# A change to a kernel

A Trainium2 kernel in raw Bass. Each change is traced through the code before it is run; then its result is given, and at the end why.

## The inputs

From the reference program:

~~~python
kernel_name = 'mk_perceiver_d2_seqx_r8_67aae6'
~~~

The reference program's inputs, by name, type and shape:

~~~text
x: float32 [1, 64, 128]
ctx_1024: float32 [1, 6272, 128]
mask_SxS2_ik0: int32 [64, 6272]
L0_xattn_W_q: float32 [128, 1024]
L0_xattn_W_k: float32 [128, 1024]
L0_xattn_W_v: float32 [128, 1024]
L0_xattn_W_o: float32 [1024, 128]
L0_attn_qkv: float32 [384, 128]
L0_attn_wo: float32 [128, 128]
L0_ffn_router_w: float32 [8, 128]
L0_ffn_gate_w: float32 [8, 512, 128]
L0_ffn_up_w: float32 [8, 512, 128]
L0_ffn_down_w: float32 [8, 128, 512]
L1_xattn_Wq: float32 [128, 1024]
L1_xattn_Wk: float32 [128, 1024]
L1_xattn_Wv: float32 [128, 1024]
L1_xattn_Wo: float32 [1024, 128]
L1_xattn_bo: float32 [128]
L1_attn_Wq: float32 [128, 128]
L1_attn_Wk: float32 [128, 128]
L1_attn_Wv: float32 [128, 128]
L1_attn_Wb: float32 [128, 4]
L1_attn_conv_w_q: float32 [128, 4]
L1_attn_conv_w_k: float32 [128, 4]
L1_attn_conv_w_v: float32 [128, 4]
L1_attn_fir_short_w: float32 [4, 32, 5]
L1_attn_fir_long_w: float32 [4, 32, 64]
L1_attn_mlp_w1: float32 [144, 128]
L1_attn_mlp_b1: float32 [128]
L1_attn_mlp_w2: float32 [128, 4]
L1_attn_mlp_b2: float32 [4]
L1_attn_logit_temp: float32 [1]
L1_attn_conv_res_logit: float32 [4]
L1_attn_rms_w: float32 [32]
L1_attn_Wo: float32 [128, 128]
L1_ffn_W_in: float32 [128, 512]
L1_ffn_b_in: float32 [512]
L1_ffn_W_out: float32 [512, 128]
L1_ffn_b_out: float32 [128]
~~~

## The kernel

This version passes the check below. Parts that the changes do not touch are left out, as marked.

~~~python
from contextlib import ExitStack
from functools import partial
import numpy as np
import concourse.bass as bass
from concourse import mybir
P = 128
S = 64
D = 128
H = 16
DK = 64
PAIRS = H // 2
NK = 6272
# ... lines 13 to 15 left out
CK = TC * P
HALF = CK // 2
RT = H * S // P
EXPERTS = 8
FF = 512
FT = FF // P
PIECE = EXPERTS * FF // 2
AH, AD = 16, 8
DH, DD = 4, 32
# ... lines 25 to 33 stand in the diff
MASK_SLOTS = 6
NEVER = -1e30
LN_EPS = 1e-5
# ... lines 37 to 40 left out
PROB_LOG = float(np.log(PROB_SCALE))
STEPS = CH * RT
BUFS, HALF_BUFS = 4, 5
PV_LAG, ADD_LAG = 5, 6
POOL_FROM = 4
TURN_BANKS, PV_BANKS = (4, 5), (6, 7)
# ... lines 47 to 49 left out
AX = mybir.AxisListType.X
F32 = mybir.dt.float32
BF16 = mybir.dt.bfloat16
F16 = mybir.dt.float16
I32 = mybir.dt.int32
U32 = mybir.dt.uint32
# ... lines 56 to 62 stand in the diff
    _at += _width
CONST_W = _at
PARAM = {}
_at = 0
for _name, _width in [("b1", 1), ("b_in", FT), ("rms_w", D), ("bo", D), ("b_out", D), ("b2", 4), ("temp", 1),
                      ("res", 2), ("wb", D), ("w2", 4), ("router", EXPERTS)]:
    PARAM[_name] = (_at, _at + _width)
    _at += _width
PARAM_W = _at
def constants():
    t = np.zeros((P, CONST_W), np.float32)
    def put(name, value):
        a, b = CONST[name]
        t[:, a:b] = value
    p = np.arange(P)[:, None]
    tok = p % S
    put("ident", np.eye(P))
    put("ones", 1.0)
# ... lines 81 to 87 stand in the diff
    ang = tok.astype(np.float32) * inv[None]
    put("cos", np.concatenate([np.cos(ang), np.cos(ang)], 1))
    put("sin", np.concatenate([-np.sin(ang), np.sin(ang)], 1))
    put("head32", p // DD == np.arange(DH)[None])
    put("iota8", np.arange(EXPERTS)[None])
    put("power", -0.5)
    put("tiny", 1e-12)
    put("w1scale", np.where(p % 4 == 3, 1.0, 1.0 / DD))
    return t
def level_masks():
    t = np.zeros((P, LEVELS, S), np.float32)
    u, at = np.arange(P)[:, None] % S, np.arange(S)[None]
# ... lines 100 to 102 left out
def build(nc, dram):
    with ExitStack() as ctx:
        def sb(name, shape, dt=F32):
            return ctx.enter_context(nc.sbuf_tensor(name, shape, dt))
        sems = {}
        def sem(name):
            if name not in sems:
                sems[name] = ctx.enter_context(nc.semaphore(name))
            return sems[name]
        ps = ctx.enter_context(nc.psum_tensor("ps", [P, 8, 512], F32))
# ... lines 113 to 123 left out
        g_scale = sb("g_scale", [P, 2])
# ... lines 125 to 132 left out
        w_qk = (w_qT, wkT)
# ... lines 134 to 142 left out
        win = sb("win", [P, FT, D])
        wout = sb("wout", [P, FT, D])
        def C(name, rows=slice(0, P)):
            return cst[rows, CONST[name][0]:CONST[name][1]]
        def W(name, rows=slice(0, P)):
            return par[rows, PARAM[name][0]:PARAM[name][1]]
        ident = C("ident")
# ... lines 150 to 161 left out
        xnT = sb("xnT", [P, P])
        GT_parts = sb("GT_parts", [P, 2, RT * P], F16)
        probs = sb("probs", [P, 4, CK])
# ... lines 165 to 175 left out
        UT = sb("UT", [P, RT, P])
        def mask_raw(c):
            if c < MASK_SLOTS:
                return moe[:, NK + c * CK:NK + (c + 1) * CK].bitcast(I32)
            return UT[:].rearrange("p r c -> p (r c)")[:, 0:CK].bitcast(I32)
# ... lines 181 to 189 stand in the diff
        ssum = sb("ssum", [P, 8])
# ... lines 191 to 197 stand in the diff
        top8 = sb("top8", [P, 8])
        topi = sb("topi", [P, 8], U32)
# ... lines 200 to 226 left out
        X = late(P, 2, DD + S)
# ... lines 228 to 256 left out
        qs = sb("qs", [P, 3])
        xq = late(P, P)
# ... lines 259 to 266 stand in the diff
        D_DVE = {"sq": 1, "r": 2, "khat": 3, "kbeta": 4, "qhat": 5, "bm": 6}
        D_EARLY = {"res": 1, "w1": 2}
# ... lines 269 to 273 left out
        WEIGHTS_AT = {24: ("in1", w_qT, "wqT1"), 27: ("in1", wkT[:], "wkT1"), 30: ("out0", wv[:], "wv0"),
                      33: ("out0", wo[:], "wo0"), 36: ("ffn", win[:], "win"), 38: ("ffn", wout[:], "wout"),
# ... lines 276 to 284 left out
        def lower_of(L, n):
            side = on_vector(L, n)
            before = sum(not on_pe(l, m) and on_vector(l, m) == side for l, m in steps_to(L, n))
            return sem("lower_dve" if side else "lower_pool"), before + 1
# ... lines 289 to 296 left out
        def turned(L, n, ago=0):
            k = dma_index(L, n) - ago
            return sem(f"turned{k % HALF_BUFS}"), 16 * (k // HALF_BUFS + 1)
        @block.sync
        def _(sp):
            def load(name, dst, src):
                sp.dma_start(dst, dram[src]).then_inc(sem("ld_" + name), 16)
# ... lines 304 to 317 left out
            def turn(L, n):
# ... lines 319 to 323 left out
                sp.dma_start_transpose(probsT_parts[:, n % BUFS, :, :].rearrange("p h (k r) -> p (h k) r", r=P),
                                       halves_of(L, n).rearrange("p h k -> p (h k)")).then_inc(turned(L, n)[0], 16)
# ... lines 326 to 334 left out
            for n in range(STEPS):
# ... lines 336 to 338 left out
                if n in WEIGHTS_AT:
                    name, t, src = WEIGHTS_AT[n]
# ... lines 341 to 357 left out
        def flash_pe(pe, L):
            base = L * STEPS
            def score(n):
                c, r, b = n // RT, n % RT, n % 2
# ... lines 362 to 368 stand in the diff
                    for g_part, c_part in ((0, 0), (0, 1), (1, 0)):
                        keys = 2 * c * CK + c_part * CK + at
                        ins = pe.matmul(ps[:, 2 * b + h, 0:width], GT_parts[:, g_part, r * P:(r + 1) * P],
# ... lines 372 to 385 left out
            def pv(n):
                c, b, bank = n // RT, n % BUFS, PV_BANKS[n % len(PV_BANKS)]
# ... lines 388 to 394 left out
                else:
                    pe.wait_ge(*turned(L, n))
                for p_part, c_part in ((0, 0), (0, 1), (1, 0)):
                    for k in range(TC):
                        at = 2 * c * CK + c_part * CK + k * D
                        ins = pe.matmul(ps[:, bank, 0:D], probsT_parts[:, b, p_part, k * P:(k + 1) * P],
# ... lines 401 to 407 stand in the diff
                    score(i + 2)
                if 1 <= i < STEPS - 2 and on_pe(L, i - 1):
# ... lines 410 to 420 left out
        def flash_act(act, L):
            base = L * STEPS
            def exps(n):
                if n >= RT:
                    act.wait_ge(sem("negmax_ready"), base + n + 1)
                    act.activation(alpha[:, n:n + 1], negmax[:, n:n + 1], ACT.Exp,
                                   bias=negmax[:, n + RT:n + RT + 1], scale=-1.0)
                act.wait_ge(sem("shifted"), base + n + 1)
                act.activation(probs[:, n % BUFS, :], probs[:, n % BUFS, :], ACT.Exp, bias=shifted[:, n:n + 1],
                               scale=-1.0, accum_out=chunksum[:, n:n + 1]).then_inc(sem("exp_done"), 1)
            def upper(n):
                act.wait_ge(sem("exp_done"), base + n + 1)
                if dma_index(L, n) >= HALF_BUFS:
                    act.wait_ge(*turned(L, n, HALF_BUFS))
                act.copy(halves_of(L, n)[:, 0, :], probs[:, n % BUFS, :]).then_inc(sem("upper_done"), 1)
            def turned_upper(n):
# ... lines 437 to 440 left out
                act.copy(probsT_parts[:, n % BUFS, 0, 0:4 * P], ps[:, turn_banks(n)[0], :]).then_inc(sem("p_upper"), 1)
# ... lines 442 to 453 left out
        def lower(eng, L, n):
            eng.wait_ge(sem("upper_done"), dma_index(L, n) + 1)
            eng.tensor_tensor(halves_of(L, n)[:, 1, :], probs[:, n % BUFS, :], halves_of(L, n)[:, 0, :],
                              ALU.subtract).then_inc(lower_of(L, n)[0], 1)
        def flash_dve(dve, L, aside={}):
            base = L * STEPS
            def maximum(n):
# ... lines 461 to 476 left out
                dve.tensor_tensor_reduce(out=probs[:, n % BUFS, :], in0=scored, in1=added,
                                         scale=descale[:, L:L + 1], scalar=negmax[:, n:n + 1], op0=ALU.add,
# ... lines 479 to 552 left out
        def scale_g_dve(dve, seq, L):
# ... lines 554 to 556 left out
            dve.tensor_scalar(g_scale[:, L:L + 1], b[:, 4:5], ch_back[:], HALF_SCALE, ALU.mult,
                              ALU.mult).then_inc(sem("g_scale"), 1)
            dve.wait_ge(sem("g_scale"), L + 1)
            return b[:, 4:5]
        def descale_dve(dve, seq, L, kappa):
            seq(dve.reciprocal(descale[:, L:L + 1], kappa))
            seq(dve.tensor_scalar(descale[:, L:L + 1], descale[:, L:L + 1], -(DK ** -0.5), None, ALU.mult))
        def bound_pool(pool, L):
            pool.wait_ge(sem("bound"), L + 1)
            pool.tensor_tensor(bound[:, L, 4:5], bound[:, L, 3:4], C("power"), ALU.pow).then_inc(sem("bound_root"), 1)
        def norm_dve(dve, seq, i):
# ... lines 568 to 571 left out
            dve.tensor_scalar(xn[:], x[:], mv[:, 0:1], rstd[:], ALU.subtract, ALU.mult).then_inc(sem("ln_xn"), 1)
# ... lines 573 to 576 left out
            dve.tensor_copy(xnT[:], ps[:, 7, 0:P]).then_inc(sem("ln_xnT"), 1)
            dve.wait_ge(sem("ln_xnT"), i + 1)
        def norm_pool(pool, i):
            pool.wait_ge(sem("ln_var"), i + 1)
            pool.tensor_tensor(rstd[:], veps[:], C("power"), ALU.pow).then_inc(sem("ln_rstd"), 1)
        def stay_warm(pe, bank, k):
            for _ in range(k):
                pe.matmul(ps[:, bank, 0:P], ident, ident, start=True, stop=True)
        def norm_pe(pe, i):
# ... lines 586 to 588 left out
            pe.transpose(ps[:, 7, 0:P], xn[:], ident).then_inc(sem("ln_turned"), 1)
            stay_warm(pe, 2, 2)
        def fold_q_pe(pe, i, src):
            if i == 0:
                for j in range(PAIRS):
                    ins = pe.matmul(ps[:, j // 4, j % 4 * S:(j % 4 + 1) * S], wq[:, j * P:(j + 1) * P], src[:, 0:S],
                                    start=True, stop=True)
                ins.then_inc(sem("q_ready"), 1)
                stay_warm(pe, 6, 5)
                pe.wait_ge(sem("q_copied"), 2)
                for swap in range(2):
                    for k in range(PAIRS // 2):
                        for par_ in range(2):
                            rows, half = slice(par_ * DK, (par_ + 1) * DK), par_ ^ swap
                            j, col = 4 * half + k, k * P + par_ * S
                            ins = pe.matmul(ps[:, 4 + half, col:col + S], wkT[rows, j, :], QT[rows, j, :],
                                            start=True, stop=True)
                            if swap == 0 and k == PAIRS // 2 - 1:
                                ins.then_inc(sem("q_ready"), 1)
                    if swap == 0:
                        pe.wait_ge(sem("q_ready"), 3)
                ins.then_inc(sem("g_ready"), 2)
                stay_warm(pe, 6, 5)
                pe.wait_ge(sem("squares"), 2)
                pe.matmul(ps[:, 7, 2 * D:2 * D + 3], C("ones"), squares[:, 0:3], start=True,
# ... lines 614 to 626 stand in the diff
                    rows = slice(par_ * DK, (par_ + 1) * DK)
                    ins = pe.matmul(ps[:, QK_BANKS[par_][j // 4], j % 4 * D:(j % 4 + 1) * D], w_qT[rows, j, :],
                                    wkT[rows, j, :], start=True, stop=True)
            ins.then_inc(sem("w_folded"), 1)
        def fold_weights_act(act):
            act.wait_ge(sem("w_folded"), 1)
            for par_ in range(2):
                for half in range(2):
                    act.copy(w_qk[par_][:, 4 * half:4 * half + 4, :].rearrange("p j d -> p (j d)"),
                             ps[:, QK_BANKS[par_][half], :]).then_inc(sem("w_qk_ready"), 1)
        def fold_q_dve(dve, seq, i):
            if i == 0:
# ... lines 639 to 645 left out
                bound_dve(dve, seq, 0, ps[:, 7, 2 * D:2 * D + 3])
                ctxT_first_dve(dve, 0)
# ... lines 648 to 669 stand in the diff
                           accum_out=ch_amax[:, c:c + 1]).then_inc(sem("ch_max"), 1)
        def fold_q_act(act, i):
            if i == 0:
                loaded(act, "in0")
                act.activation(scrap[:, 0:PAIRS * D], wkT[:].rearrange("p j d -> p (j d)"), ACT.Square,
# ... lines 675 to 677 left out
                act.copy(QT[:, 4:8, :].rearrange("p j s -> p (j s)"), ps[:, 1, 0:4 * S]).then_inc(
                    sem("q_copied"), 1)
                act.wait_ge(sem("q_copied"), 2)
                act.activation(scrap[:, PAIRS * D:PAIRS * D + PAIRS * S], QT.rearrange("p j s -> p (j s)"), ACT.Square,
                               accum_out=squares[:, 1:2]).then_inc(sem("squares"), 1)
                channel_sum_act(act, 4)
# ... lines 684 to 690 stand in the diff
            act.wait_ge(sem("g_scale"), i + 1)
            act.activation(GT_parts[:, 0, 4 * P:8 * P], ps[:, 5, :], ACT.Copy,
                           scale=g_scale[:, i:i + 1]).then_inc(sem("g_upper"), 1)
        def project_pe(pe, L, i):
            for j in range(PAIRS):
# ... lines 696 to 727 left out
        def project_act(act, i):
            act.wait_ge(sem("o_ready"), 2 * i + 2)
            act.copy(*output_half(1)).then_inc(sem("o_copied_act"), 1)
        def turn_u_pe(pe, L, tiles):
            for r in tiles:
                pe.wait_ge(sem("u_scaled"), L * RT + r + 1)
                bank = 0 if r == RT - 1 else 4 + r // 4
                col = 0 if r == RT - 1 else r % 4 * P
# ... lines 736 to 742 left out
        def turn_u_act(act, L):
            def scale(r):
                act.wait_ge(sem("den_inverted"), L * RT + r + 1)
                act.wait_ge(sem("u_added"), L * STEPS + (CH - 1) * RT + r + 1)
                act.activation(U[:, r, :], U[:, r, :], ACT.Copy, scale=rden[:, r:r + 1]).then_inc(sem("u_scaled"), 1)
            def copy(half, a, b):
                act.wait_ge(sem("u_turned"), 3 * L + half + 1)
                act.activation(UT[:, a:b, :].rearrange("p r c -> p (r c)"), ps[:, 4 + half, 0:(b - a) * P], ACT.Copy,
                               scale=u_back[:]).then_inc(sem("ut_copied"), 1)
# ... lines 752 to 759 left out
        def _(pe):
# ... lines 761 to 769 left out
            pe.wait_ge(sem("g_copied"), 1)
# ... lines 771 to 779 left out
            pe.wait_ge(sem("w_qk_ready"), 2)
            pe.matmul(ps[:, 0, 0:2 * D], xnT[:], a_w[:, 0:2 * D], start=True, stop=True)
            pe.matmul(ps[:, 1, 0:D], xnT[:], a_w[:, 2 * D:3 * D], start=True, stop=True).then_inc(sem("a_given"), 1)
            stay_warm(pe, 6, 6)
            pe.wait_ge(sem("a_made"), A_MADE["rotated"])
            pe.transpose(ps[:, 2, 0:P], qk[:, 0:D], ident)
# ... lines 786 to 811 stand in the diff
            norm_pe(pe, 2)
            pe.wait_ge(sem("ln_xnT"), 3)
            loaded(pe, "par", "experts")
            pe.matmul(ps[:, 0, 0:EXPERTS], xnT[:], W("router"), start=True, stop=True).then_inc(sem("m_logits"), 1)
            def gate_up(e):
                if e >= 4:
                    pe.wait_ge(sem("m_h"), e - 3)
                for i, w in enumerate((gateT, upT)):
                    for f in range(FT):
                        for side in range(2):
                            at = (e * FT + f) * P + side * S
                            col = (i * FT + f) * S
# ... lines 824 to 847 left out
            stay_warm(pe, 4, 4)
            pe.wait_ge(sem("m_summed"), 1)
# ... lines 850 to 857 stand in the diff
            project_pe(pe, 1, 1)
            stay_warm(pe, 6, 3)
            pe.wait_ge(sem("o1_ready"), 1)
            pe.transpose(ps[:, 7, 0:P], o1, ident).then_inc(sem("o1_turned"), 1)
            stay_warm(pe, 6, 2)
# ... lines 863 to 869 stand in the diff
                ins = pe.matmul(ps[:, 3, r * S:(r + 1) * S], GT[:, r, :], o1T[:, 0:S], start=True, stop=True)
            ins.then_inc(sem("b_scores"), 1)
            pe.wait_ge(sem("f_wq"), 2)
            for f in range(FT):
                ins = pe.transpose(ps[:, 5, f * P:(f + 1) * P], wqi[:, f, :], ident)
            ins.then_inc(sem("f_wturned"), 1)
            stay_warm(pe, 6, 14)
# ... lines 877 to 884 left out
            for jj in range(2):
                rows = slice(jj * S, (jj + 1) * S)
# ... lines 887 to 892 left out
            def conv(i, bank, col):
                for k in range(TAPS):
                    for side in range(2):
                        rows = slice(side * S, (side + 1) * S)
# ... lines 897 to 899 left out
            def fir(first, last):
                for k in range(first, last):
                    for side in range(2):
                        rows = slice(side * S, (side + 1) * S)
# ... lines 904 to 906 left out
            def by_head(bank, left, right):
                for h in range(DH):
                    dims, side = slice(h * DD, (h + 1) * DD), h // 2
# ... lines 910 to 912 left out
            def hop_y(level):
                for a in range(2):
                    for side in range(2):
                        rows = slice(side * S, (side + 1) * S)
# ... lines 917 to 919 left out
            def hop_x(level, right, width):
                for a in range(2):
                    for side in range(2):
                        rows = slice(side * S, (side + 1) * S)
# ... lines 924 to 928 left out
            for side in range(2):
                rows = slice(side * S, (side + 1) * S)
# ... lines 931 to 934 left out
            pe.matmul(ps[:, 2, 0:2 * S], C("block32"), sq, start=True, stop=True).then_inc(sem("d_given"), 1)
            pe.wait_ge(sem("d_act"), D_ACT["v"])
            loaded(pe, "fir")
            for side in range(2):
                rows = slice(side * S, (side + 1) * S)
                pe.matmul(ps[rows, 6, 0:S], vpad[rows, FIR_L - 1:], ident[rows, rows], start=True, stop=True)
            for k in range(FIR_S):
                for side in range(2):
                    rows = slice(side * S, (side + 1) * S)
                    at = FIR_L - FIR_S + k
# ... lines 945 to 948 left out
            for side in range(2):
                rows = slice(side * S, (side + 1) * S)
# ... lines 951 to 972 left out
            for a in range(2):
                for side in range(2):
                    rows = slice(side * S, (side + 1) * S)
# ... lines 976 to 997 left out
            for side in range(2):
                rows = slice(side * S, (side + 1) * S)
# ... lines 1000 to 1005 left out
            for i in range(2):
                pe.wait_ge(sem("f_amx"), i + 1)
                pe.transpose(ps[0:1, 1, 0:P], amx[:], ident).then_inc(sem("f_amxT"), 1)
# ... lines 1009 to 1023 left out
        def _(pool):
            steps = [0]
            def pseq(ins):
# ... lines 1027 to 1032 stand in the diff
            pool.memset(negmax[:, 0:RT], 3e38).then_inc(sem("cleared"), 1)
            pool.memset(ch_amax[:, CH:CH + 1], 1e-20)
            pool.memset(zero[:], 0.0).then_inc(sem("zeroed"), 1)
# ... lines 1036 to 1047 left out
            def ctxT_lower(c):
                pool.tensor_tensor(ctxT_parts[:, (2 * c + 1) * CK:(2 * c + 2) * CK], ctxT_raw[:, c * CK:(c + 1) * CK],
                                   ctxT_parts[:, 2 * c * CK:(2 * c + 1) * CK], ALU.subtract).then_inc(
# ... lines 1051 to 1069 left out
            def quantise_weights(k, stage):
# ... lines 1071 to 1075 left out
                elif stage == 1:
                    pseq(pool.tensor_scalar(q, q, ROUND, ROUND, ALU.add, ALU.subtract))
                elif stage == 2:
                    pseq(pool.tensor_scalar(q, q, -128.0, 127.0, ALU.max, ALU.min))
                else:
                    pool.tensor_tensor(q, q, back, ALU.mult).then_inc(sem("f_wq"), 1)
# ... lines 1082 to 1088 stand in the diff
                    bound_pool(pool, 1)
                norm_pool(pool, i)
                if i == 3:
                    pool.wait_ge(sem("m_down"), EXPERTS // 2)
                    for n in range(STEPS):
# ... lines 1094 to 1097 left out
                        if n == 30:
                            pool.tensor_copy(LT.rearrange("p l a t -> p (l a) t"),
                                             C("pairs")[:, 0:S].unsqueeze(1).broadcast_to([P, 2 * LEVELS, S])).then_inc(
# ... lines 1101 to 1103 left out
                    pool.tensor_tensor(conv_w, conv_w, d_w[:, 0:3 * D].rearrange("p (i d) -> p i d", i=3).unsqueeze(
                        2).broadcast_to([P, 3, TAPS, D]), ALU.mult).then_inc(sem("d_convw"), 1)
# ... lines 1106 to 1109 left out
        def _(act):
            steps = [0]
            def seq(ins):
                steps[0] += 1
                ins.then_inc(sem("act_step"), 1)
                act.wait_ge(sem("act_step"), steps[0])
# ... lines 1116 to 1122 left out
            fold_weights_act(act)
            act.wait_ge(sem("w_qk_ready"), 4)
# ... lines 1125 to 1134 stand in the diff
            act.activation(tmpp[:, 2:3], tmpp[:, 1:2], ACT.Ln, bias=1.0).then_inc(sem("d_ln"), 1)
            act.wait_ge(sem("m_nlog"), 1)
            act.activation(eprob[:], ps[:, 0, 0:EXPERTS], ACT.Exp, bias=nlog[:]).then_inc(sem("m_exp"), 1)
# ... lines 1138 to 1142 left out
            act.activation(sres[:, 1, :], W("res"), ACT.Exp, scale=-1.0).then_inc(sem("d_early"), 1)
            loaded(act, "delta")
            act.activation(w1s[:], w1s[:], ACT.Copy, scale=C("w1scale", slice(0, 16))).then_inc(sem("d_early"), 1)
# ... lines 1146 to 1151 left out
            act.activation(sm, sm2, ACT.Exp, scale=DK ** -0.5).then_inc(sem("b_exp"), 1)
            act.wait_ge(sem("b_pturned"), 1)
            act.copy(PT.rearrange("p j c -> p (j c)"), ps[:, 4, :]).then_inc(sem("b_pcopied"), 1)
# ... lines 1155 to 1164 left out
            act.activation(tb, ps[:, 1, S:2 * S], ACT.Tanh, scale=0.5).then_inc(sem("d_act"), 1)
            act.wait_ge(sem("d_given"), D_GIVEN["norm"])
            act.activation(rn.rearrange("p a t -> p (a t)"), ps[:, 2, 0:2 * S], ACT.Sqrt,
                           bias=C("tiny")).then_inc(sem("d_act"), 1)
# ... lines 1169 to 1171 left out
            act.copy(X[:, :, DD:], ps[:, 0:2, 0:S]).then_inc(sem("d_x"), 1)
            for level in range(LEVELS - 2):
                act.wait_ge(sem("d_hop"), 2 * level + 2)
                act.copy(X.rearrange("p a c -> p (a c)"), ps[:, 0, 0:2 * (DD + S)]).then_inc(sem("d_x"), 1)
            act.wait_ge(sem("d_hop"), 2 * LEVELS - 2)
            act.copy(w.rearrange("p a c -> p (a c)"), ps[:, 0, 0:2 * DD]).then_inc(sem("d_x"), 1)
# ... lines 1178 to 1180 left out
            act.copy(u_s.rearrange("p a c -> p (a c)"), ps[:, 0, 0:2 * DD]).then_inc(sem("d_x"), 1)
# ... lines 1182 to 1187 left out
            act.activation(hg.rearrange("p h t -> p (h t)"), ps[:, 4, 0:DH * S], ACT.Gelu,
                           bias=W("b1")).then_inc(sem("d_gelu"), 1)
            act.wait_ge(sem("d_gshift"), 1)
            act.activation(gsm, gsm, ACT.Exp, scale=rtemp[:]).then_inc(sem("d_gexp"), 1)
            for f in range(FT):
                if f == 0:
                    act.wait_ge(sem("f_hidden"), 1)
                ins = act.activation(hid[:, f, :], ps[:, 3, f * S:(f + 1) * S], ACT.Gelu,
                                     bias=par[:, PARAM["b_in"][0] + f:PARAM["b_in"][0] + f + 1])
            ins.then_inc(sem("f_gelu"), 1)
        @block.vector
        def _(dve):
            steps = [0]
            def seq(ins):
                steps[0] += 1
                ins.then_inc(sem("dve_step"), 1)
                dve.wait_ge(sem("dve_step"), steps[0])
# ... lines 1205 to 1213 left out
            dve.wait_ge(sem("a_given"), A_GIVEN["qkv"])
            heads = ps[:, 0, 0:2 * D].rearrange("p (h d) -> p h d", d=AD)
            r1, r2 = rot1.rearrange("p (h d) -> p h d", d=AD), rot2.rearrange("p (h d) -> p h d", d=AD)
            hd = AD // 2
            dve.tensor_tensor(r1, heads, C("cos").unsqueeze(1).broadcast_to([P, 2 * AH, AD]), ALU.mult)
            dve.tensor_tensor(r2[:, :, 0:hd], heads[:, :, hd:AD],
                              C("sin")[:, 0:hd].unsqueeze(1).broadcast_to([P, 2 * AH, hd]), ALU.mult)
# ... lines 1221 to 1253 stand in the diff
            dve.wait_ge(sem("m_logits"), 1)
            dve.tensor_reduce(nlog[:], ps[:, 0, 0:EXPERTS], AX, ALU.max, negate=True).then_inc(sem("m_nlog"), 1)
# ... lines 1256 to 1259 left out
            for k in range(2):
                dve.tensor_scalar(chosen[:, k, :], C("iota8"), topf[:, k:k + 1], None, ALU.is_equal)
# ... lines 1262 to 1290 left out
            seq(dve.tensor_scalar(pair_coef[:, 0, :], sides[:, 0, :], C("half")[:, 0:1], None, ALU.mult))
            seq(dve.scalar_tensor_tensor(pair_coef[:, 1, :], sides[:, 1, :], C("half")[:, 1:2], pair_coef[:, 0, :],
                                         ALU.mult, ALU.add))
# ... lines 1294 to 1307 left out
            def keep_o1():
                seq(dve.tensor_tensor(o1, xn[:], W("bo"), ALU.add))
                seq(dve.tensor_tensor(x[:], x[:], W("bo"), ALU.add))
            def weight_max(i, w):
                loaded(dve, "ffn")
                seq(dve.tensor_reduce(wamx[:, i * FT:(i + 1) * FT], w[:], AX, ALU.max, apply_absolute_value=True))
            def weight_scales():
# ... lines 1315 to 1317 left out
                dve.reciprocal(wsc[:, 1, :], wsc[:, 0, :]).then_inc(sem("f_scales"), 1)
            def residual_gate():
                dve.wait_ge(sem("d_early"), D_EARLY["res"])
                seq(dve.tensor_scalar(sres[:, 1, :], sres[:, 1, :], 1.0, None, ALU.add))
                seq(dve.reciprocal(sres[:, 2, :], sres[:, 1, :]))
            def temperature():
                dve.wait_ge(sem("d_ln"), 1)
                seq(dve.scalar_tensor_tensor(tmpp[:, 3:4], W("temp"), 0.0, tmpp[:, 2:3], ALU.max, ALU.add))
                seq(dve.tensor_scalar(tmpp[:, 3:4], tmpp[:, 3:4], 1e-6, None, ALU.add))
# ... lines 1327 to 1333 stand in the diff
            dve.tensor_tensor(o1, o1, ps[:, 3, 0:D], ALU.add).then_inc(sem("o1_ready"), 1)
            dve.wait_ge(sem("o1_turned"), 1)
# ... lines 1336 to 1338 left out
            sc = ps[:, 3, :].rearrange("p (h t) -> p h t", h=8)
            seq(dve.tensor_reduce(smx[:], sc, AX, ALU.max))
            dve.tensor_tensor(sm2, sc, smx[:].unsqueeze(2).broadcast_to([P, 8, S]),
                              ALU.subtract).then_inc(sem("b_shifted"), 1)
# ... lines 1343 to 1387 left out
            def square_sums(b, i):
                dve.wait_ge(sem("d_squares"), i)
                dve.tensor_reduce(stat(b, 3), heads_of(sqs, b), AX, ALU.add).then_inc(sem("d_l2"), 1)
# ... lines 1391 to 1399 left out
            dve.tensor_tensor(Bm, ps[:, 3:5, 0:S], C("upto").unsqueeze(1).broadcast_to([P, 2, S]),
                              ALU.mult).then_inc(sem("d_dve"), 1)
# ... lines 1402 to 1479 left out
def kernel(**inputs):
# ... lines 1481 to 1483 left out
    def rows(name, width):
        return np.broadcast_to(a[name].reshape(1, width), (P, width))
    par = {
        "b1": a["L1_attn_mlp_b1"].reshape(D, 1), "b_in": a["L1_ffn_b_in"].reshape(FT, P).T,
        "rms_w": np.tile(rows("L1_attn_rms_w", DD), (1, DH)), "bo": rows("L1_xattn_bo", D),
# ... lines 1489 to 1492 left out
    def tiles(w):
# ... lines 1494 to 1516 left out
        "win": tiles(a["L1_ffn_W_in"].T), "wout": tiles(a["L1_ffn_W_out"]),
# ... lines 1518 to 1537 left out
~~~

## The check

Each version is built for the chip and then run in the instruction-level simulator with its race detector on. The run must end, and the outputs must be finite and agree with the reference within bounds. A version can fail by a data race, a semaphore race, a deadlock, NaN or inf, wrong values, a read of memory that it has not written, or a refusal by the build. The simulator fills memory that was never written with NaN and refuses most reads of bytes that still belong to an earlier tile.

## Change 1, to the kernel above

~~~diff
--- before.py
+++ after.py
@@ -25,9 +25,10 @@
 FIR_S, FIR_L, TAPS = 5, 64, 4
 LEVELS = 6
 BRANCHES = [3, 0, 2, 1]
+G_READY, G_COPIED = {0: 1, 1: 3, 2: 6}, {0: 1, 1: 3, 2: 6}
 QK_BANKS = ((0, 1), (4, 5))
 GATE_BANKS, DOWN_BANKS = (2, 3, 4, 5), (6, 7, 0, 1)
-WARM = [0, 2, 6, 6, 6, 6]
+WARM = [0, 0, 6, 6, 6, 6]
 FIR_AT = (18, 22, 27, 32, 37, 42, 47, 50)
 FLOOR = 0.08
 MASKED = -1e20
@@ -56,7 +57,7 @@
 F32R = mybir.dt.float32r
 CONST = {}
 _at = 0
-for _name, _width in [("ident", P), ("ones", P), ("block32", P), ("later", S), ("upto", S), ("head8", AH),
+for _name, _width in [("ident", P), ("ones", P), ("block32", P), ("later", S), ("upto", S), ("head8", DH),
                       ("half", 2), ("pairs", P), ("cos", AD), ("sin", AD), ("head32", DH), ("iota8", EXPERTS),
                       ("power", 1), ("tiny", 1), ("w1scale", 1)]:
     CONST[_name] = (_at, _at + _width)
@@ -81,7 +82,7 @@
     put("block32", p // DD == np.arange(P)[None] // DD)
     put("later", np.arange(S)[None] > tok)
     put("upto", tok <= np.arange(S)[None])
-    put("head8", p // AD == np.arange(AH)[None])
+    put("head8", (p % DD // AD == np.arange(DH)[None]) * AD ** -0.5)
     put("half", p // S == np.arange(2)[None])
     put("pairs", p % S == np.arange(P)[None] % S)
     inv = (1.0 / 10000.0 ** (np.arange(0, AD, 2, dtype=np.float32) / AD)).astype(np.float32)
@@ -181,9 +182,9 @@
         OT = sb("OT", [P, PAIRS, 2, S])
         QT = OT[:, 0:4, :, :].rearrange("p j a s -> p (j a) s")
         qk = probsT[:, 1, 0:2 * D]
-        vblk = sb("vblk", [P, PAIRS, 2, AD])
+        vblk = sb("vblk", [P, PAIRS, 2, 2 * AD])
         aqT = probsT[:, 1, 2 * D:3 * D]
-        kexp = UT[:].rearrange("p r (a t) -> p (r a) t", a=2)
+        kexp = UT[:].rearrange("p r (a t) -> p (r a) t", a=2)[:, 0:DH, :]
         sm = probs[:, 0, 0:8 * S].rearrange("p (h t) -> p h t", h=8)
         sm2 = probs[:, 1, 0:8 * S].rearrange("p (h t) -> p h t", h=8)
         smx = sb("smx", [P, 8])
@@ -191,7 +192,6 @@
         PT = probsT[:, 0, 0:4 * P].rearrange("p (j c) -> p j c", j=4)
         rot1 = PT[:, 0:2, :].rearrange("p a b -> p (a b)")
         rot2 = PT[:, 2:4, :].rearrange("p a b -> p (a b)")
-        o_s = sb("o_s", [S, D])
         oT = sb("oT", [P, 2, S])
         nlog = sb("nlog", [P, 1])
         eprob = sb("eprob", [P, EXPERTS])
@@ -259,8 +259,8 @@
         hid = late(P, FT, S)
         out_s = late(S, D)
         block = ctx.enter_context(nc.Block())
-        A_MADE = {"rotated": 1, "kexp": 2, "probs": 3, "ocopied": 4, "oT": 5}
-        A_GIVEN = {"qkv": 1, "turned": 2, "scores": 3, "pturned": 4, "out": 5, "oturned": 6, "y": 7}
+        A_MADE = {"rotated": 1, "kexp": 2, "oT": 3}
+        A_GIVEN = {"qkv": 1, "turned": 2, "scores": 3, "pturned": 5, "out": 7, "y": 8}
         D_GIVEN = {"qk": 1, "v": 2, "norm": 3, "short": 4, "vb": 5, "a": 6, "gram": 7, "b": 8, "u": 9, "o": 10, "long": 11,
                    "sturned": 12, "hidden": 13, "gate": 14, "mturned": 15, "y": 16}
         D_ACT = {"qk": 1, "v": 2, "tanh": 3, "root": 4}
@@ -362,7 +362,7 @@
                 if n >= 2:
                     pe.wait_ge(sem("negmax_ready"), base + n - 1)
                 if n == RT // 2:
-                    pe.wait_ge(sem("g_copied"), 2 * L + 2)
+                    pe.wait_ge(sem("g_copied"), G_COPIED[L + 1] - 1)
                 if r == 0 and L == 0:
                     pe.wait_ge(sem("ctxT_ready"), c + 1)
                 for h, (at, width) in enumerate(((0, 4 * P), (4 * P, CK - 4 * P))):
@@ -401,7 +401,13 @@
                                         ctxN_parts[:, at:at + D], start=(p_part == 0 and c_part == 0 and k == 0),
                                         stop=(p_part == 1 and k == TC - 1))
                 ins.then_inc(sem("pv_done"), 1)
+            if L == 1:
+                fold_half_pe(pe, 1, xnT, 0)
+                pe.wait_ge(sem("g_copied"), G_COPIED[1])
             score(0)
+            if L == 1:
+                fold_half_pe(pe, 1, xnT, 1)
+                pe.wait_ge(sem("g_copied"), G_COPIED[1] + 1)
             score(1)
             for i in range(STEPS + PV_LAG):
                 if i + 2 < STEPS:
@@ -614,13 +620,18 @@
                           stop=True).then_inc(sem("bound_summed"), 1)
                 return
             for half in range(2):
-                for k in range(PAIRS // 2):
-                    for par_ in range(2):
-                        for side in range(2):
-                            rows, col = slice(side * S, (side + 1) * S), k * P + par_ * S
-                            ins = pe.matmul(ps[rows, 4 + half, col:col + S], w_qk[par_][:, 4 * half + k, rows],
-                                            src[:, 0:S], start=True, stop=True)
-                ins.then_inc(sem("g_ready"), 1)
+                fold_half_pe(pe, i, src, half)
+        def fold_half_pe(pe, i, src, half):
+            for k in range(PAIRS // 2):
+                bank = 6 if i == 1 and half == k == 0 else 4 + half
+                for par_ in range(2):
+                    for side in range(2):
+                        rows, col = slice(side * S, (side + 1) * S), k * P + par_ * S
+                        ins = pe.matmul(ps[rows, bank, col:col + S], w_qk[par_][:, 4 * half + k, rows], src[:, 0:S],
+                                        start=True, stop=True)
+                if bank == 6:
+                    ins.then_inc(sem("g_ready"), 1)
+            ins.then_inc(sem("g_ready"), 1)
         def fold_weights_pe(pe):
             for j in range(PAIRS):
                 for par_ in range(2):
@@ -648,22 +659,30 @@
                 ctxT_first_dve(dve, 1)
             if i < 2:
                 kappa = scale_g_dve(dve, seq, i)
-            dve.wait_ge(sem("g_ready"), 2 * i + 1)
+            dve.wait_ge(sem("g_ready"), G_READY[i])
+            if i == 1:
+                for tiles, bank in ((slice(0, P), 6), (slice(P, 4 * P), 4)):
+                    dve.wait_ge(sem("g_ready"), G_READY[1] + (bank == 4))
+                    seq(dve.tensor_scalar(GT_parts[:, 0, tiles], ps[:, bank, tiles], g_scale[:, 1:2], None, ALU.mult))
+                    g_lower_dve(dve, 1, tiles, bank)
+                    if bank == 6:
+                        descale_dve(dve, seq, 1, kappa)
+                return
             if i == 2:
                 dve.tensor_copy(GT[:, 0:4, :].rearrange("p r c -> p (r c)"), ps[:, 4, :]).then_inc(
                     sem("g_copied"), 1)
                 return
             seq(dve.tensor_scalar(GT_parts[:, 0, 0:4 * P], ps[:, 4, :], g_scale[:, i:i + 1], None, ALU.mult))
-            g_lower_dve(dve, i, 0)
+            g_lower_dve(dve, i, slice(0, 4 * P), 4)
             descale_dve(dve, seq, i, kappa)
-            if i == 0:
-                g_lower_dve(dve, i, 1)
-        def g_lower_dve(dve, i, half):
-            if half == 1:
+            g_lower_dve(dve, i, slice(4 * P, 8 * P), 5)
+        def g_lower_dve(dve, i, cols, bank):
+            if bank == 5:
                 dve.wait_ge(sem("g_upper"), i + 1)
-            cols = slice(half * 4 * P, (half + 1) * 4 * P)
-            dve.scalar_tensor_tensor(GT_parts[:, 1, cols], ps[:, 4 + half, :], g_scale[:, i:i + 1],
-                                     GT_parts[:, 0, cols], ALU.mult, ALU.subtract).then_inc(sem("g_copied"), 1)
+            at = cols.start % (4 * P)
+            dve.scalar_tensor_tensor(GT_parts[:, 1, cols], ps[:, bank, at:at + cols.stop - cols.start],
+                                     g_scale[:, i:i + 1], GT_parts[:, 0, cols], ALU.mult,
+                                     ALU.subtract).then_inc(sem("g_copied"), 1)
         def channel_sum_act(act, c):
             act.wait_ge(sem(f"ld_ctxT{c}"), 16)
             act.activation(probs[:, c // 4, :], ctxT_raw[:, c * CK:(c + 1) * CK], ACT.Abs,
@@ -684,7 +703,7 @@
                 act.wait_ge(sem("ch_scale"), 1)
                 act.activation(ctxT_parts[:, 0:CK], ctxT_raw[:, 0:CK], ACT.Copy,
                                scale=ch_scale[:]).then_inc(sem("ctxT_upper"), 1)
-            act.wait_ge(sem("g_ready"), 2 * i + 2)
+            act.wait_ge(sem("g_ready"), G_READY[i] + (2 if i == 1 else 1))
             if i == 2:
                 act.copy(GT[:, 4:8, :].rearrange("p r c -> p (r c)"), ps[:, 5, :]).then_inc(sem("g_upper"), 1)
                 return
@@ -786,26 +805,30 @@
             pe.transpose(ps[:, 2, P:2 * P], qk[:, D:2 * D], ident).then_inc(sem("a_given"), 1)
             stay_warm(pe, 6, 6)
             pe.wait_ge(sem("a_made"), A_MADE["kexp"])
-            for hh in range(2):
-                ins = pe.matmul(ps[hh * S:(hh + 1) * S, 3, :], aqT[:, hh * S:(hh + 1) * S],
-                                kexp[:, 8 * hh:8 * hh + 8, :], start=True, stop=True)
+            pe.wait_ge(sem("w_qk_ready"), 4)
+            for half in range(2):
+                for hh in range(2):
+                    dims = slice((2 * hh + half) * DD, (2 * hh + half + 1) * DD)
+                    ins = pe.matmul(ps[hh * S:(hh + 1) * S, 3 + half, 0:4 * S], aqT[dims, 0:S], kexp[dims, :, :],
+                                    start=True, stop=True)
+                ins.then_inc(sem("a_given"), 1)
+            stay_warm(pe, 6, 22)
+            for half in range(2):
+                pe.wait_ge(sem("a_probs"), half + 1)
+                for k in range(2):
+                    j = 2 * half + k
+                    ins = pe.transpose(ps[:, half, k * P:(k + 1) * P], sm[:, 2 * j:2 * j + 2, :].rearrange("p a t -> p (a t)"),
+                                       ident)
+                ins.then_inc(sem("a_given"), 1)
+            for half in range(2):
+                pe.wait_ge(sem("a_pcopied"), half + 1)
+                for q in (half, 2 + half):
+                    for r in range(2):
+                        pr = 2 * q + r
+                        hh, j = pr // 4, pr % 4
+                        ins = pe.matmul(ps[q * DD:(q + 1) * DD, 5, 0:S], vblk[:, pr, :, :].rearrange("p r c -> p (r c)"),
+                                        PT[:, j, hh * S:(hh + 1) * S], start=(r == 0), stop=(r == 1))
             ins.then_inc(sem("a_given"), 1)
-            stay_warm(pe, 6, 24)
-            pe.wait_ge(sem("a_made"), A_MADE["probs"])
-            for j in range(4):
-                ins = pe.transpose(ps[:, 4, j * P:(j + 1) * P], sm[:, 2 * j:2 * j + 2, :].rearrange("p a t -> p (a t)"),
-                                   ident)
-            ins.then_inc(sem("a_given"), 1)
-            stay_warm(pe, 6, 4)
-            pe.wait_ge(sem("a_pcopied"), 1)
-            for hh in range(2):
-                for j in range(4):
-                    pr = 4 * hh + j
-                    ins = pe.matmul(ps[0:S, 5, pr * 16:(pr + 1) * 16], PT[:, j, hh * S:(hh + 1) * S],
-                                    vblk[:, pr, :, :].rearrange("p a d -> p (a d)"), start=True, stop=True)
-            ins.then_inc(sem("a_given"), 1)
-            pe.wait_ge(sem("a_made"), A_MADE["ocopied"])
-            pe.transpose(ps[:, 6, 0:S], o_s[:], C("ident", slice(0, S))[:, 0:S]).then_inc(sem("a_given"), 1)
             pe.wait_ge(sem("a_made"), A_MADE["oT"])
             pe.matmul(ps[:, 5, 128:256], oT[:].rearrange("p a s -> p (a s)"), a_w[:, 3 * D:4 * D],
                       start=True, stop=True).then_inc(sem("a_given"), 1)
@@ -850,8 +873,6 @@
             pe.matmul(ps[:, 3, 0:D], C("pairs"), xn[:], start=True, stop=True).then_inc(sem("m_paired"), 1)
             norm_pe(pe, 3)
             pe.wait_ge(sem("ln_xnT"), 4)
-            fold_q_pe(pe, 1, xnT)
-            pe.wait_ge(sem("g_copied"), 3)
             flash_pe(pe, 1)
             turn_u_pe(pe, 1, range(4, RT - 1))
             loaded(pe, "out1")
@@ -863,7 +884,7 @@
             pe.wait_ge(sem("o1T_ready"), 1)
             fold_q_pe(pe, 2, o1T)
             stay_warm(pe, 6, 1)
-            pe.wait_ge(sem("g_copied"), 5)
+            pe.wait_ge(sem("g_copied"), G_COPIED[2])
             for r in range(RT):
                 if r == RT // 2:
                     pe.wait_ge(sem("g_upper"), 3)
@@ -1027,6 +1048,7 @@
                 steps[0] += 1
                 ins.then_inc(sem("pool_step"), 1)
                 pool.wait_ge(sem("pool_step"), steps[0])
+            pool.memset(vblk[:], 0.0).then_inc(sem("vblk_cleared"), 1)
             pool.memset(alpha[:, 0:RT], 0.0)
             pool.memset(den[:], 0.0).then_inc(sem("cleared"), 1)
             pool.memset(U[:], 0.0).then_inc(sem("cleared"), 1)
@@ -1082,7 +1104,7 @@
             for i in range(1, 5):
                 if i == 2:
                     pool.wait_ge(sem("u_turned"), 3)
-                    pool.wait_ge(sem("a_shifted"), 1)
+                    pool.wait_ge(sem("a_max"), 2)
                     pool.memset(den[:], 0.0).then_inc(sem("cleared"), 1)
                     pool.memset(U[:], 0.0).then_inc(sem("cleared"), 1)
                 if i == 3:
@@ -1125,10 +1147,16 @@
             seq(act.activation(scrap[:, 0:PAIRS * D], wq[:], ACT.Square, accum_out=squares[:, 3:4]))
             act.activation(scrap[:, 0:PAIRS * D], wkT[:].rearrange("p j d -> p (j d)"), ACT.Square,
                            accum_out=squares[:, 4:5]).then_inc(sem("squares"), 1)
-            act.wait_ge(sem("a_shifted"), 1)
-            act.activation(sm, sm2, ACT.Exp, scale=float(1.0 / np.sqrt(AD))).then_inc(sem("a_exp"), 1)
-            act.wait_ge(sem("a_given"), A_GIVEN["pturned"])
-            act.copy(PT.rearrange("p j c -> p (j c)"), ps[:, 4, :]).then_inc(sem("a_pcopied"), 1)
+            for half in range(2):
+                act.wait_ge(sem("a_max"), half + 1)
+                for k in range(4):
+                    r = 4 * half + k
+                    ins = act.activation(sm[:, r, :], sm2[:, r, :], ACT.Exp, bias=smx[:, r:r + 1])
+                ins.then_inc(sem("a_exp"), 1)
+            for half in range(2):
+                act.wait_ge(sem("a_given"), A_GIVEN["pturned"] + half)
+                act.copy(PT[:, 2 * half:2 * half + 2, :].rearrange("p j c -> p (j c)"),
+                         ps[:, half, 0:2 * P]).then_inc(sem("a_pcopied"), 1)
             loaded(act, "par")
             seq(act.activation(tmpp[:, 0:1], W("temp"), ACT.Abs))
             seq(act.activation(tmpp[:, 1:2], tmpp[:, 0:1], ACT.Exp, scale=-1.0))
@@ -1221,33 +1249,39 @@
             seq(dve.tensor_tensor(r2[:, :, hd:AD], heads[:, :, 0:hd],
                                   C("sin")[:, hd:AD].unsqueeze(1).broadcast_to([P, 2 * AH, hd]), ALU.mult))
             dve.tensor_tensor(qk, rot1, rot2, ALU.add).then_inc(sem("a_made"), 1)
-            seq(dve.tensor_tensor(vblk[:], ps[:, 1, 0:D].rearrange("p (j a d) -> p j a d", j=PAIRS, a=2),
-                                  C("half").unsqueeze(1).unsqueeze(3).broadcast_to([P, PAIRS, 2, AD]), ALU.mult))
+            dve.wait_ge(sem("vblk_cleared"), 1)
+            for r in range(2):
+                ins = dve.tensor_tensor(vblk[:, r::2, r, :].rearrange("p q (a d) -> p q a d", a=2),
+                                        ps[:, 1, 0:D].rearrange("p (q r a d) -> p q r a d", q=4, r=2, a=2)[:, :, r],
+                                        C("half").unsqueeze(1).unsqueeze(3).broadcast_to([P, 4, 2, AD]), ALU.mult)
+            seq(ins)
             dve.wait_ge(sem("a_given"), A_GIVEN["turned"])
             dve.tensor_copy(aqT, ps[:, 2, 0:P])
-            dve.tensor_tensor(kexp, ps[:, 2, P:P + S].unsqueeze(1).broadcast_to([P, AH, S]),
-                              C("head8").unsqueeze(2).broadcast_to([P, AH, S]), ALU.mult).then_inc(sem("a_made"), 1)
-            dve.wait_ge(sem("a_given"), A_GIVEN["scores"])
-            sc = ps[:, 3, :].rearrange("p (h t) -> p h t", h=8)
-            seq(dve.scalar_tensor_tensor(sm, sc, 0.0, C("later").unsqueeze(1).broadcast_to([P, 8, S]),
-                                         ALU.is_equal, ALU.max))
-            seq(dve.scalar_tensor_tensor(sm2, sm, NEVER, sc, ALU.mult, ALU.add))
-            def shift(name):
-                seq(dve.tensor_reduce(smx[:], sm2, AX, ALU.max))
-                dve.tensor_tensor(sm2, sm2, smx[:].unsqueeze(2).broadcast_to([P, 8, S]),
-                                  ALU.subtract).then_inc(sem(name), 1)
+            dve.tensor_tensor(kexp, ps[:, 2, P:P + S].unsqueeze(1).broadcast_to([P, DH, S]),
+                              C("head8").unsqueeze(2).broadcast_to([P, DH, S]), ALU.mult).then_inc(sem("a_made"), 1)
             def normalise(exp_name, name):
                 dve.wait_ge(sem(exp_name), 1)
                 seq(dve.tensor_reduce(ssum[:], sm, AX, ALU.add))
                 seq(dve.reciprocal(smx[:], ssum[:]))
                 dve.tensor_tensor(sm, sm, smx[:].unsqueeze(2).broadcast_to([P, 8, S]),
                                   ALU.mult).then_inc(sem(name), 1)
-            shift("a_shifted")
-            normalise("a_exp", "a_made")
+            for half in range(2):
+                rs = slice(4 * half, 4 * half + 4)
+                dve.wait_ge(sem("a_given"), A_GIVEN["scores"] + half)
+                sc = ps[:, 3 + half, 0:4 * S].rearrange("p (h t) -> p h t", h=4)
+                seq(dve.scalar_tensor_tensor(sm[:, rs, :], sc, 0.0, C("later").unsqueeze(1).broadcast_to([P, 4, S]),
+                                             ALU.is_equal, ALU.max))
+                seq(dve.scalar_tensor_tensor(sm2[:, rs, :], sm[:, rs, :], NEVER, sc, ALU.mult, ALU.add))
+                dve.tensor_reduce(smx[:, rs], sm2[:, rs, :], AX, ALU.max, negate=True).then_inc(sem("a_max"), 1)
+            for half in range(2):
+                rs = slice(4 * half, 4 * half + 4)
+                dve.wait_ge(sem("a_exp"), half + 1)
+                seq(dve.tensor_reduce(ssum[:, rs], sm[:, rs, :], AX, ALU.add))
+                seq(dve.reciprocal(ssum[:, rs], ssum[:, rs]))
+                dve.tensor_tensor(sm[:, rs, :], sm[:, rs, :], ssum[:, rs].unsqueeze(2).broadcast_to([P, 4, S]),
+                                  ALU.mult).then_inc(sem("a_probs"), 1)
             dve.wait_ge(sem("a_given"), A_GIVEN["out"])
-            dve.tensor_copy(o_s[:], ps[0:S, 5, 0:D]).then_inc(sem("a_made"), 1)
-            dve.wait_ge(sem("a_given"), A_GIVEN["oturned"])
-            dve.tensor_copy(oT[:], ps[:, 6, 0:S].unsqueeze(1).broadcast_to([P, 2, S])).then_inc(sem("a_made"), 1)
+            dve.tensor_copy(oT[:], ps[:, 5, 0:S].unsqueeze(1).broadcast_to([P, 2, S])).then_inc(sem("a_made"), 1)
             dve.wait_ge(sem("a_given"), A_GIVEN["y"])
             seq(dve.tensor_tensor(x[:], x[:], ps[:, 5, 128:256], ALU.add))
             norm_dve(dve, seq, 2)
@@ -1327,7 +1361,7 @@
                 seq(dve.reciprocal(rtemp[:], tmpp[:, 3:4]))
             dve.wait_ge(sem("cleared"), 5)
             dve.wait_ge(sem("zeroed"), 1)
-            flash_dve(dve, 1, {0: partial(g_lower_dve, dve, 1, 1), 2: keep_o1, 4: partial(weight_max, 0, win), 6: partial(weight_max, 1, wout),
+            flash_dve(dve, 1, {1: partial(g_lower_dve, dve, 1, slice(4 * P, 8 * P), 5), 2: keep_o1, 4: partial(weight_max, 0, win), 6: partial(weight_max, 1, wout),
                                8: weight_scales, 20: residual_gate, 22: temperature})
             turn_u_dve(dve, 1)
             project_dve(dve, 1)
~~~

### Trace

1. Hunks in order.
 - Tables G_READY and G_COPIED added; WARM[1] goes from 2 to 0.
 - head8 narrows from 16 to 4 columns and carries AD ** -0.5.
 - vblk becomes [P, 8, 2, 16]; kexp shrinks to the first 4 of UT's 64-wide groups; o_s goes.
 - A_MADE and A_GIVEN are renumbered.
 - Flash PE: the `g_copied` wait at n == 4 changes; the layer-1 G fold moves inside, split around score(0); banks 4, 5, 6.
 - fold_half_pe, fold_q_dve, g_lower_dve and the ACT `g_ready` wait are altered.
 - The small attention on PE is split in halves: banks 3/4 scores, 0/1 transposes, 5 output.
 - Pool clears vblk and waits on `a_max`; ACT and DVE halves get `a_max`, `a_exp`, `a_probs`, `a_pcopied`.
 - The DVE aside for g_lower moves from key 0 to key 1.

2. Space. vblk grows by 128 floats (512 B), o_s frees 128 floats (512 B), and the constants lose 12 columns. The total falls.

3. `a_given` by hand: qkv 1, turned 2, scores 3 and 4 (one per half), transposes 5 and 6, out 7 (one increment after both halves), y 8. The table says 3, 5, 7, 8. DVE waits 3 + half, ACT waits 5 + half. `a_made`: rotated 1, kexp 2, oT 3. All agree.

4. Score algebra. For hh, half: `dims = slice((2 * hh + half) * DD, ...)`; lhsT aqT[dims, 0:64] and rhs kexp[dims] of 4 × 64 columns give [64, 256] at rows hh*64 of bank 3 + half. Group 2hh + half holds heads 8hh + 4half + a, and head8 selects p % 32 // 8 == a. Row 4half + a of sm at partition half hh is therefore head 8hh + r, as the pairing needs. hh = 1, half = 1 takes partitions 96 to 127, a legal row tile.

5. Do two row tiles collide in a PSUM bank? Bank 3 receives row tile 0 into partitions 0-63 and row tile 64 into 64-127. The Trainium skill (PSUM) measures collisions per bank × 32-partition quadrant, so these are apart. Bank 4 was last read by ACT for w_qk; `pe.wait_ge(sem("w_qk_ready"), 4)` covers that, and bank 5 too.

6. Softmax. DVE writes smx = -max through `negate=True`; ACT runs exp(sm2 + bias). The scale is already in kexp, and masked entries hold about -1e30, so exp gives 0. The test `is_equal` 0.0 is unaffected by a positive scale. While ACT handles rows 0-3, DVE writes rows 4-7 of sm, sm2 and smx: disjoint bytes. DVE touches sm rows 0-3 again only after `a_exp` 1, which sits on the fourth activation; ACT is strict FIFO. The reciprocal goes to ssum, so smx is not overwritten under ACT.

7. Transposes: half 0 into bank 0, half 1 into bank 1. Bank 0 held q and k, bank 1 held v; DVE read both before kexp's increment, which PE awaited. ACT copies bank 0 while PE fills bank 1, so no collision. PT overlays rot1 and rot2, whose last read precedes `a_made` 1.

8. vblk. For r = 1, `vblk[:, 1::2, 1, :]` takes pairs 1, 3, 5, 7, slot 1; the input index 32q + 16r + 8a + d is pair 2q + r. Who fills the other slot? Pool's first instruction, `pool.memset(vblk[:], 0.0)`, and DVE waits `vblk_cleared` first. Only the second write carries seq, but kexp's increment later on DVE covers both for PE. All operands are [P, 4, 2, 8], with only one tensor input in PSUM.

9. Output. q = 0: pairs 0 and 1, PT j = 0 and 1, hh = 0, output partitions 0-31; q = 2: pairs 4 and 5, hh = 1, partitions 64-95. In the second half q = 1 and q = 3 need j = 2 and 3, which `a_pcopied` 2 covers. `start=(r == 0)` clears only that quadrant, as the Trainium skill (PSUM) describes for zero regions, so the groups do not disturb one another. Output dim 32q + 16r + c equals pair*16 + c, the transposed o that oT wants. The y matmul into bank 5 waits `a_made` 3, after DVE's read.

10. Removed names: shift had its use here; the later block writes its own `b_shifted`. normalise is kept. Pool's `a_shifted` wait becomes `a_max` 2, which DVE reaches without Pool's den or U.

11. `g_ready`: i = 0 adds 2; layer 1 gives 3 (bank 6, tile 0), 4 (bank 4), 5 (bank 5); i = 2 gives 6 and 7. DVE waits 1, 3 and 4, then 6; ACT waits 2, 5, 7. `g_copied`: 2 after layer 0, then 3, 4, 5, then 6. Flash waits G_COPIED[1] - 1 = 2 and G_COPIED[2] - 1 = 5. Agreed.

12. Columns. k = 0 writes bank 6, columns 0-127; k = 1..3 bank 4, columns 128-511. DVE reads 6 at 0:128 and 4 at 128:512; g_lower's at is 0, 128, and 0 for slice(512, 1024). score(0) reads GT tile 0 only, while DVE writes tiles 1-3. score(1) waits for 4. pv's later use of bank 6 follows the PE wait for 3.

13. Deadlock? PE: fold half 0, wait 3, score(0), fold half 1 (`g_ready` 5), wait 4, score(1). DVE needs only 3 and 4 before flash. ACT needs 5, then gives `g_upper` 2. The aside at key 1 needs that, and score(4) needs its `g_copied` 5; score(2) and score(3) need only negmax for steps 0 and 1. The loop is open unless the aside sits behind step 4's maximum, and the printed lines do not show that.

14. Does a turn write bank 5 too early? PE may turn step 0 at i = 1, before score(4) waits for 5, if on_pe(1, 0) holds. ACT's read of bank 5 precedes its exps, but DVE's g_lower now comes one aside later. The definitions of on_pe and turn_banks and the flash_dve loop are left out, so this stays an open risk and not a finding.

15. descale is made after tile 0 by seq, before the first maximum on DVE. Bank 3's paired sum was consumed before `ln_xnT` 4, so score(1) may write it.

16. Forecast: every count, index and visible hand-over closes. The riskiest access is the late DVE read of bank 5 beside the turns; for an early turn only left-out lines decide. A pass is the likelier result, with a data race next.

Verdict before the run: it passes the check (chance of passing: 76 in 100).

### Result

The version passed the check. It also gave the right result on a Trainium2 chip.

## Why change 1 passed

A near version failed with a data race:

~~~text
PsumBankConflict: PSUM bank conflict (core 0): PE WRITE(ps) and the earlier Activation READ(ps) both use PSUM bank 4, partitions 0-31, and nothing orders them: the earlier instruction is Activation instruction #199 and engine PE is only synchronized with Activation instructions through #198.
Prior Instruction I-5598 : ACT TensorCopy out=[dt.float32@wkT_set:[[1024, 128], [1, 512]]] in=[dt.float32@ps_set+2048:[[4096, 128], [1, 512]]]  update:S[w_qk_ready]++1
[cut]
~~~

From that version to this one:

~~~diff
--- before.py
+++ after.py
@@ -806,4 +806,5 @@
             stay_warm(pe, 6, 6)
             pe.wait_ge(sem("a_made"), A_MADE["kexp"])
+            pe.wait_ge(sem("w_qk_ready"), 4)
             for half in range(2):
                 for hh in range(2):
~~~

The easiest place to break was the score matmuls' new use of bank 4. Before the change all of these scores went to bank 3; now `ps[hh * S:(hh + 1) * S, 3 + half, 0:4 * S]` writes bank 4 when half is 1.

That bank also held the folded weights. With `QK_BANKS = ((0, 1), (4, 5))`, `fold_weights_act` reads banks 0, 1, 4, 5 in turn, raising `w_qk_ready` to 1, 2, 3, 4. PE's earlier printed wait is for 2, which covers banks 0 and 1 only.

The near version differs by one line, `pe.wait_ge(sem("w_qk_ready"), 4)`. Without it the message names PE's write to bank 4, partitions 0-31, against Activation #199, the copy from `ps_set+2048` into `wkT_set` that updates `w_qk_ready`. PE was synchronised only through #198, which fits the wait for 2. The write is likely the score matmul with hh 0, half 1.

After its wait for 2, the old kernel wrote bank 4 first with the transposes. They waited for the probabilities, which needed ACT's `a_exp`, issued after ACT's own wait for `w_qk_ready` 4.

The rule comes from the message and the Trainium skill's PSUM page: two engines on one bank and quadrant need an order. The near version on a chip: not run.

The trace in hindsight. The forecast was right. Step 5 decided it, naming bank 4, ACT's `w_qk` read and the wait for 4. 

Step 13 (where the aside sits in the flash loop), step 14 (`on_pe`, the turn banks and the turn's waits) and step 15 (the reads of bank 3's paired sum) rested on left-out lines. The pass settles them for the simulated program: no deadlock, and no race on bank 5 or bank 3 was reported. Step 16 called the late read of bank 5 the riskiest access; the near version's failure was at bank 4, which step 5 had already closed.

To carry over. When a change moves a matmul's output to another PSUM bank, find the last reader of that bank on each other engine and check that PE's semaphore wait has the value reached after that reader, not after an earlier copy in the same series.
